# A change to a kernel

A Trainium2 kernel in raw Bass. Each change is traced through the code before it is run; then its result is given, and at the end why.

## The kernel

This version passes the check below. Parts that the changes do not touch are left out, as marked.

~~~python
from contextlib import ExitStack
import numpy as np
import concourse.bass as bass
from concourse import mybir
F32 = mybir.dt.float32
F32R = mybir.dt.float32r
BF16 = mybir.dt.bfloat16
ALU = mybir.AluOpType
ACT = mybir.ActivationFunctionType
AX = mybir.AxisListType
B, S, E = 2, 1024, 128
TOK = B * S
P = 128
H, HD = 16, 8
HQ = 4
NQUAD = H // HQ
NIT = B * NQUAD
HP = P // HQ
KB = S // P
GW = 512
NG = TOK // GW
NPART = 3
# ... lines 23 to 36 left out
class Sems:
    def __init__(self, nc, ctx):
        self.nc, self.ctx = nc, ctx
    def __call__(self, name):
        return self.ctx.enter_context(self.nc.semaphore(name))
# ... lines 42 to 44 left out
def sbuf(nc, ctx):
    return lambda name, shape, dt: ctx.enter_context(nc.sbuf_tensor(name, shape, dt))
def psum(nc, ctx):
    return lambda name, width=GW: ctx.enter_context(nc.psum_tensor(name, [P, width], F32))
# ... lines 49 to 51 left out
        sb, pb, sem = sbuf(nc, ctx), psum(nc, ctx), Sems(nc, ctx)
        Wq, Wk = sb("p0_Wq", [P, P], F32), sb("p0_Wk", [P, P], F32)
        Hs = sb("p0_Hs", [P, ROWS], F32)
        square = sb("p0_square", [P, 2, TOK], F32)
        k2 = sb("p0_k2", [P, TOK], F32)
        rest = sb("p0_rest", [P, 2, TOK], F32)
        part = sb("p0_part", [P, 2, NPART, TOK], BF16)
# ... lines 59 to 61 left out
        (loaded, proj_ready, squared, k2_done, norm_ready, part1, rest_done, part2, part3, norm_step, norm3, stored) = (
            sem(f"p0_{n}") for n in ("loaded", "proj_ready", "squared", "k2_done", "norm_ready", "part1", "rest_done",
                                     "part2", "part3", "norm_step", "norm3", "stored"))
        def grp(g):
            return slice(g * GW, (g + 1) * GW)
        with nc.Block() as block:
            @block.sync
            def _(sp):
                sp.dma_start(Wq[:], wq).then_inc(loaded, 16)
                sp.dma_start(Wk[:], wk).then_inc(loaded, 16)
                sp.dma_start(Hs[:], headsel).then_inc(loaded, 16)
                for g in range(NG):
                    for m, (dst, copies) in enumerate(((QS, NPART), (KS, NPART + 2))):
                        for i, written in enumerate((part1, part2, part3)):
                            sp.wait_ge(written, g * 2 + m + 1)
                            for at in range(i, copies, NPART):
                                sp.dma_start(dst[:, at, :, grp(g)], part[:, m, i, grp(g)]).then_inc(stored, 16)
                    sp.wait_ge(norm_step, g * 3 + 3)
                    sp.wait_ge(norm3, g + 1)
                    sp.dma_start(QN[:, :, grp(g)], npart[0:H, :, grp(g)]).then_inc(stored, 16)
                    sp.dma_start(KN[:, :, grp(g)], npart[ROWS:ROWS + H, :, grp(g)]).then_inc(stored, 16)
                sp.wait_ge(stored, NG * (NPART + NPART + 2 + 2) * 16)
# ... lines 84 to 104 left out
            def _(act):
                for g in range(NG):
                    for m, ps in enumerate((psQ, psK)):
                        act.wait_ge(proj_ready, g * 2 + m + 1)
                        nc.scalar.activation(part[:, m, 0, grp(g)], ps[g % 2][:], ACT.Copy, scale=(1.0, -2.0)[m]).then_inc(part1, 1)
                        nc.scalar.activation(square[:, m, grp(g)], ps[g % 2][:], ACT.Square).then_inc(squared, 1)
                    for m in range(2):
                        act.wait_ge(rest_done, g * 2 + m + 1)
                        nc.scalar.activation(part[:, m, 1, grp(g)], rest[:, m, grp(g)], ACT.Copy).then_inc(part2, 1)
            @block.vector
            def _(dve):
                for g in range(NG):
                    dve.wait_ge(squared, g * 2 + 1)
                    nc.vector.tensor_tensor(rest[:, 0, grp(g)], psQ[g % 2][:], part[:, 0, 0, grp(g)], ALU.subtract).then_inc(rest_done, 1)
                    dve.wait_ge(squared, g * 2 + 2)
                    nc.vector.tensor_scalar(k2[:, grp(g)], psK[g % 2][:], -2.0, None, ALU.mult).then_inc(k2_done, 1)
                    dve.wait_ge(k2_done, g + 1)
                    nc.vector.tensor_tensor(rest[:, 1, grp(g)], k2[:, grp(g)], part[:, 1, 0, grp(g)], ALU.subtract).then_inc(rest_done, 1)
                    dve.wait_ge(norm_ready, g * 2 + 2)
                    norm = psN[g % 2][0:2 * ROWS, :]
                    nc.vector.tensor_copy(npart[:, 0, grp(g)], norm).then_inc(norm_step, 1)
                    dve.wait_ge(norm_step, g * 3 + 1)
                    nc.vector.tensor_tensor(nrest[:, grp(g)], norm, npart[:, 0, grp(g)], ALU.subtract).then_inc(norm_step, 1)
                    dve.wait_ge(norm_step, g * 3 + 2)
                    nc.vector.tensor_copy(npart[:, 1, grp(g)], nrest[:, grp(g)]).then_inc(norm_step, 1)
            @block.gpsimd
            def _(pool):
                for g in range(NG):
                    for m in range(2):
                        pool.wait_ge(part2, g * 2 + m + 1)
                        nc.gpsimd.tensor_tensor(part[:, m, 2, grp(g)], rest[:, m, grp(g)], part[:, m, 1, grp(g)],
                                                ALU.subtract).then_inc(part3, 1)
                    pool.wait_ge(norm_step, g * 3 + 3)
                    nc.gpsimd.tensor_tensor(npart[:, 2, grp(g)], nrest[:, grp(g)], npart[:, 1, grp(g)], ALU.subtract).then_inc(norm3, 1)
# ... lines 139 to 146 left out
def attention_l0(nc, x_dram, wv, gamma, QS, KS, QN, KN, OC, kept, load_ahead):
    NT = len(TILES0)
    RING, LAG = 3, 2
# ... lines 150 to 152 left out
    with ExitStack() as ctx:
        sb, pb, sem = sbuf(nc, ctx), psum(nc, ctx), Sems(nc, ctx)
        QP = [sb(f"a0_QP{s}", [P, HQ, S], BF16) for s in range(2)]
        KP = [sb(f"a0_KP{s}", [P, HQ, S], BF16) for s in range(2)]
        XB = [sb(f"a0_XB{s}", [P, S], F32) for s in range(2)]
        WV = [sb(f"a0_WV{s}", [P, P], F32) for s in range(2)]
        V = [sb(f"a0_V{s}", [P, S], F32) for s in range(2)]
        PR = [sb(f"a0_PR{T}", [P, HQ, S], F32) for T in range(NT)]
        OALL = sb("a0_OALL", [P, NIT, S], F32)
        gam, ng, lo, hi = (sb(f"a0_{n}", [P, H], F32) for n in ("gam", "ng", "lo", "hi"))
        ring = [pb(f"a0_ring{r}", S) for r in range(RING)]
        OUT = pb("a0_OUT", S)
# ... lines 165 to 167 left out
        ring_filled, ring_read, clamped, masked, pv_done, out_read = (
            sem(n) for n in ("ring_filled", "ring_read", "clamped", "masked", "pv_done", "out_read"))
# ... lines 170 to 176 left out
        with nc.Block() as block:
# ... lines 178 to 181 left out
                def load(it):
                    b, q, s = it // NQUAD, it % NQUAD, it % 2
                    tok, heads = slice(b * S, (b + 1) * S), slice(q * HQ, (q + 1) * HQ)
                    got = pack_loaded[s]
                    for r in range(NPART):
                        rows = slice(r, PAIRS, NPART)
                        sp.dma_start(QP[s][rows], QS[heads, :, :, tok].rearrange("h i d t -> (i d) h t")).then_inc(got, 16)
                        sp.dma_start(KP[s][rows], KS[heads, r:r + 3, :, tok].rearrange("h i d t -> (i d) h t")).then_inc(got, 16)
                    sp.dma_start(QP[s][PAIRS:PAIRS + 3], QN[heads, :, tok].rearrange("h i t -> i h t")).then_inc(got, 16)
                    sp.dma_start(KP[s][ONES_ROW:ONES_ROW + 3], KN[heads, :, tok].rearrange("h i t -> i h t")).then_inc(got, 16)
                    sp.dma_start(XB[s][:], x_dram[:, tok]).then_inc(got, 16)
                    sp.dma_start(WV[s][:], wv[q]).then_inc(got, 16)
# ... lines 194 to 210 left out
            def _(pool):
                set_slot(pool, nc.gpsimd, 1)
                def mask(it, T, s):
                    for j in range(HQ):
                        pool.wait_ge(clamped, it * (NT * HQ) + (T * HQ + j + 1))
                        pool.nop(nofuse=True)
                        for kb, c0, n in TILES0[T]:
                            d = PR[T][:, j, c0 + n - P:c0 + n]
                            last = nc.gpsimd.affine_select(out=d, in_=d, compare_op=ALU.is_gt, fill=0.0, base=0,
                                                           pattern=[[-1, P]], channel_multiplier=1)
                        last.then_inc(masked, 1)
                with pool.Fori(0, NIT // 2) as k:
                    for s in range(2):
                        for T in range(NT):
                            mask(k * 2 + s, T, s)
            @block.tensor
            def _(pe):
# ... lines 228 to 244 left out
                def weigh(it, T, s, quarter):
# ... lines 246 to 250 left out
                    for kb, c0, w in TILES0[T]:
                        for a, b in pieces(0, w, GW // 2):
# ... lines 253 to 255 left out
                            for j in range(HQ):
                                rows = slice(j * HP, (j + 1) * HP)
                                last = nc.tensor.matmul(OUT[rows, a:b], V[s][:, kb * P + j * HP:kb * P + (j + 1) * HP],
# ... lines 259 to 287 left out
            def _(act):
                act.wait_ge(gamma_ready, 3)
                def pair(it, b_quad, s, first):
# ... lines 291 to 294 left out
                    for T in range(NT):
                        for j in range(HQ):
# ... lines 297 to 302 left out
                            nc.scalar.activation(PR[T][:, j, 0:WIDTH0[T]], ring[n % RING][:, 0:WIDTH0[T]],
                                                 ACT.Exp, scale=ng[:, head]).then_inc(ring_read, 1)
# ... lines 305 to 310 left out
            def _(dve):
                set_slot(dve, nc.vector, 0)
                dve.wait_ge(gamma_loaded, 16)
                nc.vector.tensor_scalar(ng[:], gam[:], -1.0 / float(np.sqrt(HD)), None, ALU.mult).then_inc(gamma_ready, 1)
                nc.vector.tensor_scalar(lo[:], gam[:], 0.0, None, ALU.is_lt).then_inc(gamma_ready, 1)
                dve.wait_ge(gamma_ready, 2)
                nc.vector.tensor_scalar(hi[:], lo[:], 3.0e38, 1.0, ALU.mult, ALU.add).then_inc(gamma_ready, 1)
# ... lines 318 to 324 left out
                def copy_out(it):
                    dve.wait_ge(pv_done, it * NT + NT)
                    o = OALL[:, bass.ds(it, 1), :] if not isinstance(it, int) else OALL[:, it, :]
                    nc.vector.tensor_copy(o, OUT[:]).then_inc(out_read, 1)
                def pair(it, b_quad, s, first):
                    for T in range(NT):
                        clamp(it, T, s, b_quad)
                        if T == 1 and not first:
                            copy_out(it - 1)
                pair(0, 0, 0, True)
                pair(1, 1, 1, False)
                with dve.Fori(1, NIT // 2) as k:
                    for s in range(2):
# ... lines 338 to 362 stand in the diff
            return t[:, g * GW:(g + 1) * GW]
        with nc.Block() as block:
            @block.sync
            def _(sp):
                if load_ahead is not None:
                    load_ahead(sp)
                if out is not None:
                    for g in range(NG):
                        sp.wait_ge(done, base + g + 1)
                        sp.dma_start(grp(out, g), grp(X, g)).then_inc(stored, 16)
# ... lines 373 to 437 stand in the diff
        sb, pb, sem = sbuf(nc, ctx), psum(nc, ctx), Sems(nc, ctx)
        W = sb("r0_W", [P, NE0], F32)
        bias = sb("r0_bias", [P, NE0], F32)
        tri = sb("r0_tri", [P, NGRP, NGRP], F32)
# ... lines 442 to 452 left out
        loaded, logits, scored, step, turned, copied, kept, stored = (
            sem(f"r0_{n}") for n in ("loaded", "logits", "scored", "step", "turned", "copied", "kept", "stored"))
        with nc.Block() as block:
            @block.sync
            def _(sp):
                sp.dma_start(W[:], gate_w).then_inc(loaded, 16)
                sp.dma_start(bias[:], gate_bias.partition_broadcast(P)).then_inc(loaded, 16)
                sp.dma_start(tri[:], earlier.partition_broadcast(P)).then_inc(loaded, 16)
                for g in range(NG):
                    sp.wait_ge(kept, g + 1)
                    sp.dma_start(routing[:, g * GW:(g + 1) * GW], RT[:, g * GW:(g + 1) * GW]).then_inc(stored, 16)
                sp.wait_ge(stored, 16 * NG)
            @block.tensor
            def _(pe):
                pe.wait_ge(loaded, 48)
                for t in range(NT_TOK):
                    last = nc.tensor.matmul(psL[:, t * NE0:(t + 1) * NE0], X[:, t * P:(t + 1) * P], W[:],
                                            start=True, stop=True)
                last.then_inc(logits, 1)
                pe.wait_ge(copied, 1)
                for t in range(NT_TOK):
                    last = nc.tensor.transpose(psT[t // 4][0:NE0, (t % 4) * P:(t % 4 + 1) * P], rw[:, t], consts["ident"][:])
                    if t % 4 == 3:
                        last.then_inc(turned, 1)
            @block.scalar
            def _(act):
                act.wait_ge(logits, 1)
                nc.scalar.activation(sc[:].rearrange("p t e -> p (t e)"), psL[:], ACT.Sigmoid).then_inc(scored, 1)
            @block.vector
            def _(dve):
# ... lines 483 to 527 left out
def experts_l0(nc, X, Y, routing, w_chunks):
    NW = 3
    NH = 4
# ... lines 531 to 543 left out
    with ExitStack() as ctx:
        sb, pb, sem = sbuf(nc, ctx), psum(nc, ctx), Sems(nc, ctx)
        XH, XL = sb("e0_XH", [P, TOK], F32R), sb("e0_XL", [P, TOK], F32R)
        RAW = [sb(f"e0_RAW{s}", [P, 3, P], F32) for s in range(NW)]
# ... lines 548 to 551 left out
        T = [sb(f"e0_T{s}", [P, GW], F32) for s in range(2)]
# ... lines 553 to 565 left out
        def grp(g):
            return slice(g * GW, (g + 1) * GW)
# ... lines 568 to 570 left out
                def load(c):
                    sp.dma_start(RAW[c % NW][:], w_chunks[c]).then_inc(w_loaded[c % NW], 16)
# ... lines 573 to 696 left out
def project_l1(nc, X, t, mp, late, PR, QS, KS):
    NV = 4
    with ExitStack() as ctx:
        sb, pb, sem = sbuf(nc, ctx), psum(nc, ctx), Sems(nc, ctx)
        W, DEC = t["W"], t["DEC"]
        lat, rest = PR[0:DL + 1, 2].rearrange("p j c -> p (j c)"), PR[:, 0:2].rearrange("p s w c -> p w s c")
        loaded, dec_loaded, first_stored, stored = (t[n] for n in ("loaded", "dec_loaded", "first_stored", "stored"))
        kv = sb("p1_kv", [P, TOK], F32)
        val = sb("p1_val", [P, NV, 2, GW], F32)
        early = sb("p1_early", [P, NV, NPART, S], BF16)
# ... lines 707 to 711 left out
        def grp(g):
            return slice(g * GW, (g + 1) * GW)
        def part(g, w, i):
            return (early, late)[g // 2][:, w, i, g % 2 * GW:(g % 2 + 1) * GW]
        with nc.Block() as block:
# ... lines 717 to 788 left out
            def _(dve):
                dve.wait_ge(dec_loaded, 16)
                for g in range(NG):
                    pos = slice((g % 2) * GW, (g % 2 + 1) * GW)
                    for w in range(NV + 1):
                        if w < NV:
                            if w % 2 == 0:
                                dve.wait_ge(k_ready if w else q_ready, g + 1)
                            src = (psQ if w < 2 else psK)[g % 2]
# ... lines 798 to 805 left out
            def _(pool):
                nc.gpsimd.memset(lat[DL:DL + 1, :], 1.0).then_inc(ones_set, 1)
                pool.wait_ge(ones_set, 1)
                for g in range(2):
                    for w in range(NV):
                        pool.wait_ge(part2, g * NV + w + 1)
                        nc.gpsimd.tensor_tensor(part(g, w, 2), rest[:, w, g % 2], part(g, w, 1), ALU.subtract).then_inc(part3, 1)
NHALF = 2 * NIT
NPR = 3
VC = HD + 1
VW = H * VC
# ... lines 817 to 822 left out
def ahead_l1_attention(nc, ctx, a):
    sb, sem = sbuf(nc, ctx), Sems(nc, ctx)
    return dict(
        W={n: sb(f"p1_{n}", list(a[n].shape), F32) for n in ("wq", "wk", "wv", "down", "upk")},
        WV=sb("p1_WV", [DL + 1, VW], F32), DEC=sb("p1_DEC", [P, 4, S], F32), COR=sb("a1_COR", [P, 2 * S - P], F32),
        ID=sb("a1_ID", [P, P], BF16),
        loaded=sem("p1_loaded"), dec_loaded=sem("p1_dec_loaded"), cor_loaded=sem("cor_loaded"),
        first_stored=sem("p1_first_stored"), stored=[sem(f"p1_stored{b}") for b in range(B)])
def load_ahead_l1_attention(sp, t, a):
    for n, w in t["W"].items():
        sp.dma_start(w[:], a[n]).then_inc(t["loaded"], 16)
    sp.dma_start(t["WV"][:], a["upv"]).then_inc(t["loaded"], 16)
    sp.dma_start(t["DEC"][:], a["decays"].partition_broadcast(P)).then_inc(t["dec_loaded"], 16)
    sp.dma_start(t["COR"][:], a["correct"]).then_inc(t["cor_loaded"], 16)
    sp.dma_start(t["ID"][:], a["ident16"]).then_inc(t["cor_loaded"], 16)
class MaxPacks:
    Q_LOADS, K_LOADS = 8 * 16, 12 * 16
    def __init__(self, nc, ctx, QS, KS):
        sb, sem = sbuf(nc, ctx), Sems(nc, ctx)
        self.QS, self.KS = QS, KS
        self.Q = [sb(f"a1_QM{s}", [P, 2, 2, S], BF16) for s in range(2)]
        self.K = [sb(f"a1_KM{s}", [P, 2, 2, GW], BF16) for s in range(2)]
        self.q_loaded = [sem(f"qm_loaded{s}") for s in range(2)]
        self.k_loaded = [sem(f"km_loaded{s}") for s in range(2)]
    def load_q(self, eng, it):
        b, q, s = it // NQUAD, it % NQUAD, it % 2
        for g in GROUPS:
            heads = slice(q * HQ + g // 2 * 2, q * HQ + g // 2 * 2 + 2)
            for r in range(2):
                rows = slice(g * MROWS + r, (g + 1) * MROWS, 2)
                eng.dma_start(self.Q[s][rows].rearrange("r h a t -> r (h a) t"), self.QS[heads, :, 0:2, :, b * S:(b + 1) * S].rearrange("h a i d t -> (i d) (h a) t"))\
                    .then_inc(self.q_loaded[s], 16)
    def load_k(self, eng, it):
        b, q, s = it // NQUAD, it % NQUAD, it % 2
        for g in GROUPS:
            heads = slice(q * HQ + g // 2 * 2, q * HQ + g // 2 * 2 + 2)
            tok = slice(b * S + g % 2 * GW, b * S + (g % 2 + 1) * GW)
            r0 = g * MROWS
            eng.dma_start(self.K[s][r0:r0 + MROWS:2].rearrange("r h a t -> r (h a) t"), self.KS[heads, :, 0:2, :, tok].rearrange("h a i d t -> (i d) (h a) t"))\
                .then_inc(self.k_loaded[s], 16)
# ... lines 863 to 869 stand in the diff
    NTILE = HQ * KB // 2
    NMAX = NHALF * NTILE
    LEAD = NTILE + 6
    NGROUP = NHALF * NT
# ... lines 874 to 876 left out
    FILL = GW // VW
    NFILL = -(-B * KB // FILL)
# ... lines 879 to 885 left out
    def tile_slot(m):
        return m + sum(tiles_until_turn(h) <= m for h in range(NHALF))
# ... lines 888 to 902 left out
    with ExitStack() as ctx:
        sb, pb, sem = sbuf(nc, ctx), psum(nc, ctx), Sems(nc, ctx)
        QP = [sb(f"a1_QP{s}", [PAIRS + 2, 2, HQ, 2, GW], BF16) for s in range(2)]
        KP = [sb(f"a1_KP{s}", [PAIRS + 2, HQ, 2, S], BF16) for s in range(2)]
        COR, ID, WV, stored = (t[n] for n in ("COR", "ID", "WV", "stored"))
        V = sb("a1_V", [P, B * KB, VW], F32)
        lat, rest = PR[0:DL + 1, 2].rearrange("p j c -> p (j c)"), PR[:, 0:2].rearrange("p s w c -> p w s c")
        junk = sb("a1_junk", [P, 2, S], BF16)
        OST = [sb(f"a1_OST{s}", [P, GW], F32) for s in range(2)]
        SPREAD = sb("a1_SPREAD", [P, 2, GW], F32)
        SUM, INV = ([sb(f"a1_{n}{s}", [HQ * HD, SC], F32) for s in range(2)] for n in ("SUM", "INV"))
# ... lines 914 to 922 stand in the diff
            "out_stored", "out_fetched", "inverse_stored", "inverse_spread"))
        ones_loaded, out_clear, s_filled, s_read, m_filled, m_read, masked, pv_done, out_read, neg_done, m_rows, inverse_done, scaled, mid_done, low_done, v_ready, v_kept = (
            sem(n) for n in ("ones_loaded", "out_clear", "s_filled", "s_read", "m_filled", "m_read", "masked", "pv_done", "out_read",
                             "neg_done", "m_rows", "inverse_done", "scaled", "mid_done", "low_done", "v_ready", "v_kept"))
        def load_pack_q(eng, it):
            b, q, s = it // NQUAD, it % NQUAD, it % 2
# ... lines 929 to 945 left out
        with nc.Block() as block:
            @block.sync
            def _(sp):
                def max_rows(h):
                    s = h // 2 % 2
                    sp.wait_ge(m_read, turn_slots[h] + 1)
                    for i in range(2):
                        sp.dma_start(QP[s][PAIRS + i:PAIRS + i + 1, h % 2].rearrange("p j a t -> p (j a t)"), MT[:, i, :]).then_inc(m_rows, 16)
                def store(h):
                    sp.wait_ge(out_read, h + 1)
# ... lines 956 to 969 left out
                def spread_inverse(h):
                    rows, tok = out_place(h)
                    sp.wait_ge(inverse_stored[h % 2], (h // 2 + 1) * 16)
                    sp.dma_start(SPREAD[rows, h % 2], RD[h].unsqueeze(1).to_broadcast([HQ, HD, GW])).then_inc(inverse_spread[h % 2], 16)
# ... lines 974 to 1043 left out
            def _(pe):
# ... lines 1045 to 1047 left out
                def max_tile(m):
# ... lines 1049 to 1056 left out
                    for var in (1, 0):
                        for half in range(2):
                            a, b = (half * GW, min(cut, (half + 1) * GW)) if var else (max(cut, half * GW), (half + 1) * GW)
                            if a < b:
                                rows = slice((2 * (j // 2) + half) * MROWS, (2 * (j // 2) + half + 1) * MROWS)
                                last = nc.tensor.matmul(mring[k % 2][:, a:b], mp.Q[s][rows, j % 2, var, row * P:(row + 1) * P],
                                                        mp.K[s][rows, j % 2, var, a - half * GW:b - half * GW], start=True, stop=True)
                    last.then_inc(m_filled, 1)
                def turn(h):
# ... lines 1066 to 1068 left out
                    for part in range(2):
                        last = nc.tensor.transpose(mring[k % 2][0:2 * NTILE, part * GW:part * GW + P // 2].bitcast(BF16),
# ... lines 1071 to 1078 left out
                def scores(g, j):
# ... lines 1080 to 1087 left out
                    for a, b, kb, var in segments(T, h % 2):
                        last = nc.tensor.matmul(ring[n % NRING][:, a - h % 2 * GW:b - h % 2 * GW],
# ... lines 1090 to 1093 left out
                def weigh(g):
# ... lines 1095 to 1102 left out
                    for a, b, kb, var in segments(T, h % 2):
                        a, b = a - h % 2 * GW, b - h % 2 * GW
                        for j in range(HQ):
                            v0 = (q * HQ + j) * VC
                            last = nc.tensor.matmul(OUT[j * HP:j * HP + VC, a:b], V[:, b0 + kb, v0:v0 + VC],
                                                    PR[:, g % NPR, j, a:b], start=(T == 0), stop=(T == NT - 1), skip_group_check=True)
                    last.then_inc(pv_done, 1)
                def values(f):
                    if f >= NRING:
                        pe.wait_ge(v_kept, f - NRING + 1)
                    for n in range(f * FILL, min(f * FILL + FILL, B * KB)):
                        last = nc.tensor.matmul(ring[f % NRING][:, n % FILL * VW:(n % FILL + 1) * VW], lat[:, n * P:(n + 1) * P], WV[:],
                                                start=True, stop=True)
                    last.then_inc(v_ready, 1)
# ... lines 1117 to 1133 left out
                for g in range(NGROUP + LAG):
                    if g < NGROUP:
                        for j in range(HQ - 1):
                            scores(g, j)
                        maxima(g)
# ... lines 1139 to 1144 stand in the diff
                    act.wait_ge(pv_done, (h + 1) * NT)
                    if h >= 2:
                        act.wait_ge(out_stored[h % 2], h // 2 * 16)
                    nc.scalar.activation(OST[h % 2][:], OUT[:], ACT.Copy).then_inc(out_read, 1)
                def keep_values(f):
                    n = min(FILL, B * KB - f * FILL)
                    act.wait_ge(v_ready, f + 1)
                    nc.scalar.activation(V[:, f * FILL:f * FILL + n].rearrange("p n c -> p (n c)"), ring[f % NRING][:, 0:n * VW], ACT.Copy).then_inc(v_kept, 1)
                for n in range(8):
                    w, half = n % 4, n // 4
                    nc.scalar.activation(late[:, w, 1, half * GW:(half + 1) * GW], rest[:, w, half], ACT.Copy).then_inc(mid_done, 1)
# ... lines 1156 to 1158 left out
                for g in range(NGROUP):
                    for j in range(HQ):
                        n = g * HQ + j
                        act.wait_ge(s_filled, n + 1)
                        if j == 0 and g >= NPR:
                            act.wait_ge(pv_done, g - NPR + 1)
                        nc.scalar.activation(PR[:, g % NPR, j, :], ring[n % NRING][:], ACT.Exp).then_inc(s_read, 1)
# ... lines 1166 to 1171 stand in the diff
                    h, i, k = m // NTILE, m % NTILE, tile_slot(m)
                    row, at = h % 2 * 4 + i // HQ, MAX_ORDER[i % HQ] * 4 + i // HQ
                    dve.wait_ge(m_filled, k + 1)
                    c = S - P - row * P
                    nc.vector.tensor_tensor_reduce(out=junk[:, i % 2, :], in0=mring[k % 2][:], in1=COR[:, c:c + S], scale=1.0,
                                                   scalar=-3.0e38, op0=ALU.mult, op1=ALU.max,
                                                   accum_out=top[h % 2][:, at:at + 1]).then_inc(m_read, 1)
                def negate(h):
                    dve.wait_ge(m_read, tile_slot((h + 1) * NTILE - 1) + 1)
                    tops = top[h % 2][:].rearrange("p (j r) -> p j r", j=HQ)
                    high, low = (neg_part[:, i, :].rearrange("p (j a r) -> p j a r", j=HQ, a=2) for i in range(2))
                    nc.vector.tensor_scalar(high, tops.unsqueeze(2).to_broadcast([P, HQ, 2, NTILE // HQ]), -1.0, None, ALU.mult).then_inc(neg_done, 1)
                    dve.wait_ge(neg_done, 3 * h + 1)
                    for a in range(2):
                        nc.vector.scalar_tensor_tensor(low[:, :, a], tops, -1.0, high[:, :, a], ALU.mult, ALU.subtract).then_inc(neg_done, 1)
                def keep_rows(h):
# ... lines 1188 to 1192 left out
                    nc.vector.tensor_copy(MT[:], turned).then_inc(m_read, 1)
                def invert(h):
                    dve.wait_ge(out_fetched[h % 2], (h // 2 + 1) * 32)
                    nc.vector.reciprocal(INV[h % 2][:], SUM[h % 2][:]).then_inc(inverse_done, 1)
                def scale(h):
# ... lines 1198 to 1230 left out
def ahead_l1(nc, ctx):
    sb, sem = sbuf(nc, ctx), Sems(nc, ctx)
    return dict(
        W=sb("r1_W", [P, NE1], F32), tri=sb("r1_tri", [P, NE1, NE1], F32),
        RAW=[sb(f"e1_RAW{s}", [P, 2, HID], F32) for s in range(2)],
        BF=sb("e1_BF", [P, NX1 * CH1], F32), BP=sb("e1_BP", [P, NX1], F32),
        route_loaded=sem("r1_loaded"), bias_loaded=sem("bias_loaded"), w_loaded=[sem(f"w_loaded{s}") for s in range(2)])
def load_ahead_l1(sp, t, a):
    sp.dma_start(t["W"][:], a["wr"]).then_inc(t["route_loaded"], 16)
    sp.dma_start(t["tri"][:], a["earlier"].partition_broadcast(P)).then_inc(t["route_loaded"], 16)
    for e in range(2):
        sp.dma_start(t["RAW"][e][:], a["w_experts"][e]).then_inc(t["w_loaded"][e], 16)
    sp.dma_start(t["BF"][:], a["bias_fc"]).then_inc(t["bias_loaded"], 16)
    sp.dma_start(t["BP"][:], a["bias_proj"]).then_inc(t["bias_loaded"], 16)
def experts_l1(nc, X, Y, t, consts, gates_dram, w_experts):
# ... lines 1246 to 1248 left out
    NF, NH, ND = 3, 4, 4
    TURN_AT = 28
    LATE = 31
    with ExitStack() as ctx:
        sb, pb, sem = sbuf(nc, ctx), psum(nc, ctx), Sems(nc, ctx)
        W, tri, RAW, BF, BP = (t[n] for n in ("W", "tri", "RAW", "BF", "BP"))
# ... lines 1255 to 1277 left out
        def grp(g):
            return slice(g * GW, (g + 1) * GW)
# ... lines 1280 to 1283 left out
        with nc.Block() as block:
# ... lines 1285 to 1305 left out
            def _(pool):
                for e in range(NX1):
                    s = e % 2
                    pool.wait_ge(w_loaded[s], (e // 2 + 1) * 16)
                    if e >= 2:
                        pool.wait_ge(down_done, (e - 1) * SE)
                    nc.gpsimd.tensor_copy(WH[s][:], RAW[s][:]).then_inc(w_split[s], 1)
                    pool.wait_ge(w_split[s], (e // 2) * 5 + 1)
                    for k in range(2):
                        for c in range(0, HID, 2 * P):
                            nc.gpsimd.tensor_tensor(WL[s][:, k, c:c + 2 * P], RAW[s][:, k, c:c + 2 * P],
                                                    WH[s][:, k, c:c + 2 * P].bitcast(F32), ALU.subtract).then_inc(w_split[s], 1)
# ... lines 1318 to 1346 left out
                        last = nc.tensor.matmul(psR[g * G1:(g + 1) * G1, (m % 4) * P:(m % 4 + 1) * P], gates[:, m], consts["ident"][:],
                                                start=True, stop=True)
# ... lines 1349 to 1386 left out
            def _(dve):
# ... lines 1388 to 1415 left out
                def add(u):
# ... lines 1417 to 1455 left out
                v.tensor_tensor(gates[:, :, 0:NE1], pr[:], wide(sm[:]), ALU.mult).then_inc(copied, 1)
# ... lines 1457 to 1474 left out
def build(nc, a, out):
    q0 = nc.dram_tensor("q0_parts", (H, NPART, HD, TOK), BF16).ap()
    k0 = nc.dram_tensor("k0_parts", (H, NPART + 2, HD, TOK), BF16).ap()
    qn0 = nc.dram_tensor("q0_norm_parts", (H, NPART, TOK), BF16).ap()
    kn0 = nc.dram_tensor("k0_norm_parts", (H, NPART, TOK), BF16).ap()
    row = TOK + 2 * P
    q1 = nc.dram_tensor("q1_parts", (H, 2, NPART, HD, row), BF16).ap()
    k1 = nc.dram_tensor("k1_parts", (H, 2, NPART, HD, row), BF16).ap()
    o1 = nc.dram_tensor("o1_sums", (NHALF, P, GW), F32).ap()
    r1 = nc.dram_tensor("o1_inverse", (NHALF, HQ, GW), F32).ap()
    gates1 = nc.dram_tensor("gates1", (NE1, TOK), F32).ap()
    routing0 = nc.dram_tensor("routing0", (NE0, TOK), F32).ap()
# ... lines 1487 to 1512 stand in the diff
            Y = sbuf(nc, part)("Y_m0", [P, TOK], F32)
            route_l0(nc, X, a["gate_w"], a["gate_bias"], a["earlier"], consts, routing0)
# ... lines 1515 to 1536 stand in the diff
    from concourse.bass_utils import run_bass_kernel_spmd
    w = {n: np.asarray(v) for n, v in inputs.items()}
    def by_quad(m):
        o = np.zeros((NQUAD, m.shape[0], HQ, HP), m.dtype)
        o[..., :HD] = m.reshape(m.shape[0], NQUAD, HQ, HD).transpose(1, 0, 2, 3)
        return o.reshape(NQUAD, m.shape[0], P)
    def with_sums(m):
        o = np.zeros((DL + 1, H, VC), m.dtype)
# ... lines 1545 to 1555 left out
    first = np.concatenate([w["L1_ffn_Wfc_s"][None], w["L1_ffn_Wfc"]])
    second = np.concatenate([w["L1_ffn_Wproj_s"][None], w["L1_ffn_Wproj"]])
    second = second.reshape(NE1 + 1, CH1, P, P).transpose(0, 2, 1, 3).reshape(NE1 + 1, P, HID)
    bias_fc = np.concatenate([w["L1_ffn_bfc_s"][None], w["L1_ffn_bfc"]]).reshape(-1, P).T
    bias_proj = np.concatenate([w["L1_ffn_bproj_s"][None], w["L1_ffn_bproj"]]).T
    pos = DECAY * (np.arange(S) - S // 2)
    scale = E ** -0.5
    decays = np.stack([scale * np.exp(pos), scale * np.exp(-pos), np.exp(-pos), np.exp(pos)])
    correct = np.ones((P, 2 * S - P))
    row, col = np.arange(P)[:, None], np.arange(P)[None, :]
    correct[:, S - P:S] = np.exp(-2 * DECAY * np.maximum(col - row, 0))
# ... lines 1567 to 1583 stand in the diff
    arrays = {f"in_{n}": np.ascontiguousarray(v) for n, v in arrays.items()}
    nc = bacc.Bacc("TRN2", target_bir_lowering=False, num_devices=1)
    aps = {n[3:]: nc.dram_tensor(n, v.shape, mybir.dt.from_np(v.dtype), kind="ExternalInput").ap() for n, v in arrays.items()}
    out = nc.dram_tensor("out_xT", (P, TOK), F32, kind="ExternalOutput").ap()
    build(nc, aps, out)
    r = run_bass_kernel_spmd(nc, [arrays], core_ids=[0])
    return r.results[0]["out_xT"].T.reshape(B, S, E)
~~~

## The check

Each version is built for the chip and then run in the instruction-level simulator with its race detector on. The run must end, and the outputs must be finite and agree with the reference within bounds. A version can fail by a data race, a semaphore race, a deadlock, NaN or inf, wrong values, a read of memory that it has not written, or a refusal by the build. The simulator fills memory that was never written with NaN and refuses most reads of bytes that still belong to an earlier tile.

## Change 1, to the kernel above

~~~diff
--- before.py
+++ after.py
@@ -338,25 +338,23 @@
                         pair(k * 2 + s, (k % 2) * 2 + s, s, False)
                 copy_out(NIT - 1)
 def norm_signals(sem):
-    return {n: sem(f"norm_{n}") for n in ("mean", "centred", "squared", "variance", "dev", "inv", "spread", "done",
-                                          "delta", "y_ready")}
-def add_and_norm(nc, name, X, Y, consts, signals, turn, W=None, OC=None, ready=None, out=None, load_ahead=None):
-    mean_of = consts["mean_of"]
+    return {n: sem(f"norm_{n}") for n in ("centred", "squared", "variance", "kept", "dev", "inv", "spread", "done")}
+def normalise(nc, name, X, consts, signals, turn, Y=None, update=None, C=None, out=None, load_ahead=None):
     TG = GW // P
     with ExitStack() as ctx:
         sb, pb, sem = sbuf(nc, ctx), psum(nc, ctx), Sems(nc, ctx)
         base = turn * NG
-        C = [sb(f"{name}_C{g}", [P, GW], F32) for g in range(NG)]
         Q = [sb(f"{name}_Q{g}", [P, GW], F32) for g in range(NG)]
+        CS = [sb(f"{name}_CS{g}", [P, GW], F32) for g in range(NG)]
         dev_of = sb(f"{name}_dev_of", [P, NG, TG], F32)
         inv_of = sb(f"{name}_inv_of", [P, NG, TG], F32)
-        first = [pb(f"{name}_mean{g}") for g in range(NG)]
+        warm = sb(f"{name}_warm", [P, 1], F32)
+        begun = C is not None
+        if not begun:
+            C = [pb(f"{name}_C{g}") for g in range(NG)]
         scale = [pb(f"{name}_scale{g}") for g in range(NG)]
-        mean, centred, squared, variance, dev, inv, spread, done = (
-            signals[n] for n in ("mean", "centred", "squared", "variance", "dev", "inv", "spread", "done"))
-        if W is not None:
-            delta, y_ready = (signals[n] for n in ("delta", "y_ready"))
-            with_terms = turn // 2
+        centred, squared, variance, kept, dev, inv, spread, done = (
+            signals[n] for n in ("centred", "squared", "variance", "kept", "dev", "inv", "spread", "done"))
         if out is not None:
             stored = sem(f"{name}_stored")
         def grp(t, g):
@@ -373,65 +371,82 @@
                     sp.wait_ge(stored, 16 * NG)
             @block.tensor
             def _(pe):
+                def variance_of(g):
+                    pe.wait_ge(squared, base + g + 1)
+                    for t in range(TG):
+                        last = nc.tensor.matmul(scale[g][:, t:t + 1], Q[g][:, t * P:(t + 1) * P], consts["mean_of"][:],
+                                                start=True, stop=True)
+                    last.then_inc(variance, 1)
                 def spread_inverse(g):
                     pe.wait_ge(inv, base + g + 1)
                     for t in range(TG):
                         last = nc.tensor.matmul(scale[g][:, t * P:(t + 1) * P], inv_of[:, g, t:t + 1].to_broadcast([P, P]),
                                                 consts["ident"][:], start=True, stop=True)
                     last.then_inc(spread, 1)
-                if W is not None:
+                if update is None:
                     for g in range(NG):
-                        for arrived, count in ready(g):
+                        nc.tensor.matmul(C[g][:], consts["centre"][:], grp(Y, g), start=True, stop=True).then_inc(centred, 1)
+                else:
+                    if not begun:
+                        update.centre_weights(pe, scale[NG - 1])
+                        for g in range(NG):
+                            nc.tensor.matmul(C[g][:], consts["centre"][:], grp(X, g), start=True, stop=False, skip_group_check=True)
+                    pe.wait_ge(update.weights_kept, 1)
+                    for g in range(NG):
+                        for arrived, count in update.ready(g):
                             pe.wait_ge(arrived, count)
-                        nc.tensor.matmul(first[g][:], W[:], grp(OC, g), start=True, stop=True).then_inc(delta, 1)
-                for g in range(NG):
-                    if W is not None:
-                        pe.wait_ge(y_ready, with_terms * NG + g + 1)
-                    nc.tensor.matmul(first[g][:], mean_of[:], grp(Y, g), start=True, stop=True).then_inc(mean, 1)
-                for g in range(NG):
-                    pe.wait_ge(squared, base + g + 1)
-                    for t in range(TG):
-                        last = nc.tensor.matmul(scale[g][:, t:t + 1], Q[g][:, t * P:(t + 1) * P], mean_of[:, 0:1],
-                                                start=True, stop=True)
-                    last.then_inc(variance, 1)
-                    if g:
-                        spread_inverse(g - 1)
+                        nc.tensor.matmul(C[g][:], update.centred_weights[:], grp(update.OC, g), start=False, stop=True,
+                                         skip_group_check=True).then_inc(centred, 1)
+                variance_of(0)
+                for g in range(1, NG):
+                    variance_of(g)
+                    spread_inverse(g - 1)
                 spread_inverse(NG - 1)
+            @block.scalar
+            def _(act):
+                nc.scalar.activation(warm[:], consts["eps"][:], ACT.Sqrt)
+                if update is not None and not begun:
+                    update.keep_weights(act, scale[NG - 1])
+                for g in range(NG):
+                    act.wait_ge(centred, base + g + 1)
+                    nc.scalar.activation(Q[g][:], C[g][:], ACT.Square).then_inc(squared, 1)
+                for g in range(NG):
+                    act.wait_ge(variance, base + g + 1)
+                    nc.scalar.activation(dev_of[:, g], scale[g][:, 0:TG], ACT.Sqrt, bias=consts["eps"][:]).then_inc(dev, 1)
             @block.vector
             def _(dve):
-                if W is not None:
-                    for g in range(NG):
-                        dve.wait_ge(delta, with_terms * NG + g + 1)
-                        nc.vector.tensor_tensor(grp(Y, g), grp(X, g), first[g][:], ALU.add).then_inc(y_ready, 1)
-                    dve.wait_ge(y_ready, (with_terms + 1) * NG)
-                def centre(g):
-                    dve.wait_ge(mean, base + g + 1)
-                    nc.vector.tensor_tensor(C[g][:], grp(Y, g), first[g][:], ALU.subtract).then_inc(centred, 1)
                 def invert(g):
                     dve.wait_ge(dev, base + g + 1)
                     nc.vector.reciprocal(inv_of[:, g], dev_of[:, g]).then_inc(inv, 1)
-                centre(0)
-                centre(1)
-                for g in range(NG):
+                def rescale(g):
+                    dve.wait_ge(spread, base + g + 1)
+                    dve.wait_ge(kept, base + g + 1)
+                    nc.vector.tensor_tensor(grp(X, g), CS[g][:], scale[g][:], ALU.mult).then_inc(done, 1)
+                for g in range(NG):
+                    dve.wait_ge(centred, base + g + 1)
+                    nc.vector.tensor_copy(CS[g][:], C[g][:]).then_inc(kept, 1)
+                invert(0)
+                for g in range(1, NG):
                     invert(g)
-                    if g + 2 < NG:
-                        centre(g + 2)
-                    dve.wait_ge(spread, base + g + 1)
-                    nc.vector.tensor_tensor(grp(X, g), C[g][:], scale[g][:], ALU.mult).then_inc(done, 1)
+                    rescale(g - 1)
+                rescale(NG - 1)
                 dve.wait_ge(done, base + NG)
-            @block.scalar
-            def _(act):
-                def square(g):
-                    act.wait_ge(centred, base + g + 1)
-                    nc.scalar.activation(Q[g][:], C[g][:], ACT.Square).then_inc(squared, 1)
-                square(0)
-                for g in range(NG):
-                    if g + 1 < NG and g < 1:
-                        square(g + 1)
-                    act.wait_ge(variance, base + g + 1)
-                    nc.scalar.activation(dev_of[:, g], scale[g][:, 0:TG], ACT.Sqrt, bias=consts["eps"][:]).then_inc(dev, 1)
-                    if g + 2 < NG:
-                        square(g + 2)
+class OutputProduct:
+    def __init__(self, nc, ctx, name, consts, OC, ready):
+        sb, sem = sbuf(nc, ctx), Sems(nc, ctx)
+        self.nc, self.consts, self.OC, self.ready = nc, consts, OC, ready
+        self.turned_weights = sb(f"WOT{name}", [P, P], F32)
+        self.centred_weights = sb(f"WOC{name}", [P, P], F32)
+        self.loaded, self.weights_centred, self.weights_kept = (sem(f"wo{name}_{n}") for n in ("loaded", "centred", "kept"))
+    def load(self, sp, src):
+        sp.dma_start(self.turned_weights[:], src).then_inc(self.loaded, 16)
+    def centre_weights(self, pe, bank):
+        pe.wait_ge(self.loaded, 16)
+        self.nc.tensor.matmul(bank[:, 0:P], self.turned_weights[:], self.consts["centre"][:], start=True, stop=True)\
+            .then_inc(self.weights_centred, 1)
+    def keep_weights(self, act, bank):
+        act.wait_ge(self.weights_centred, 1)
+        self.nc.scalar.activation(self.centred_weights[:], bank[:, 0:P], ACT.Copy).then_inc(self.weights_kept, 1)
 NT_TOK = TOK // P
 def route_l0(nc, X, gate_w, gate_bias, earlier, consts, routing):
     with ExitStack() as ctx:
@@ -863,7 +878,7 @@
             for i in range(2):
                 eng.dma_start(self.K[s][r0 + 1 + i * 2 * HD:r0 + (i + 1) * 2 * HD:2].rearrange("r h a t -> r (h a) t"), self.KS[heads, :, 1 - i, :, tok].rearrange("h a d t -> d (h a) t"))\
                     .then_inc(self.k_loaded[s], 16)
-def attention_l1(nc, t, mp, late, PR, ones16, QS, KS, OD, RD, OC):
+def attention_l1(nc, t, mp, late, PR, ones16, QS, KS, OD, RD, OC, X, consts, C, output):
     NT = KB + 1
     LAG = 2
     NRING = 3
@@ -914,9 +929,9 @@
         top = [sb(f"a1_top{s}", [P, NTILE], F32) for s in range(2)]
         neg_part = sb("a1_neg_part", [P, 2, 2 * NTILE], BF16)
         MT = sb("a1_MT", [2 * NTILE, 2, P], BF16)
-        ring = [pb(f"a1_ring{r}") for r in range(NRING)]
+        ring = C[0:NRING]
         mring = [pb(f"a1_mring{r}", S) for r in range(2)]
-        OUT = pb("a1_OUT")
+        OUT = C[NRING]
         pack_loaded = [sem(f"pack_loaded{s}") for s in range(2)]
         cor_loaded = t["cor_loaded"]
         out_stored, out_fetched, inverse_stored, inverse_spread = ([sem(f"{n}{half}") for half in range(2)] for n in (
@@ -1139,6 +1154,15 @@
                         scores(g, HQ - 1)
                     if g >= LAG:
                         weigh(g - LAG)
+                pe.wait_ge(m_read, tile_slot(NMAX - 1) + 2)
+                output.centre_weights(pe, mring[0])
+                pe.wait_ge(s_read, NGROUP * HQ)
+                for g in range(NG):
+                    if g == NRING:
+                        pe.wait_ge(out_read, NHALF)
+                    nc.tensor.matmul(C[g][:], consts["centre"][:], X[:, g * GW:(g + 1) * GW], start=True, stop=False, skip_group_check=True)
+                for _ in range(30):
+                    nc.tensor.matmul(mring[1][:, 0:GW], ID[:], ID[:].unsqueeze(1).to_broadcast([P, GW // P, P]), start=True, stop=True)
             @block.scalar
             def _(act):
                 def copy_out(h):
@@ -1166,6 +1190,7 @@
                     if g % NT == LAG - 1 and g >= NT:
                         copy_out(g // NT - 1)
                 copy_out(NHALF - 1)
+                output.keep_weights(act, mring[0])
             @block.vector
             def _(dve):
                 def take_max(m):
@@ -1487,26 +1512,27 @@
     with ExitStack() as ctx:
         sb = sbuf(nc, ctx)
         X = sb("X", [P, TOK], F32)
-        mean_of, ident = sb("mean_of", [P, P], F32), sb("ident", [P, P], F32)
+        mean_of, ident, centre = sb("mean_of", [P, 1], F32), sb("ident", [P, P], F32), sb("centre", [P, P], F32)
         eps = sb("eps", [P, 1], F32)
-        consts = dict(mean_of=mean_of, ident=ident, eps=eps)
+        consts = dict(mean_of=mean_of, ident=ident, centre=centre, eps=eps)
         loaded = Sems(nc, ctx)("x_loaded")
         signals = norm_signals(Sems(nc, ctx))
         with nc.Block() as block:
             @block.sync
             def _(sp):
-                for tile, src in ((X, a["xT"]), (mean_of, a["mean_of"]), (ident, a["ident"]), (eps, a["eps"])):
+                for tile, src in ((X, a["xT"]), (mean_of, a["mean_of"]), (ident, a["ident"]), (centre, a["centre"]), (eps, a["eps"])):
                     sp.dma_start(tile[:], src).then_inc(loaded, 16)
-                sp.wait_ge(loaded, 64)
+                sp.wait_ge(loaded, 80)
         project_l0(nc, X, a["wq0"], a["wk0"], a["head_sum"], q0, k0, qn0, kn0)
         with ExitStack() as part:
-            OC, WO = sbuf(nc, part)("OC0", [P, TOK], F32), sbuf(nc, part)("WO0", [P, P], F32)
-            wo_loaded, kept = Sems(nc, part)("wo0_loaded"), [Sems(nc, part)(f"out0_kept{b}") for b in range(B)]
+            OC = sbuf(nc, part)("OC0", [P, TOK], F32)
+            kept = [Sems(nc, part)(f"out0_kept{b}") for b in range(B)]
+            output0 = OutputProduct(nc, part, "0", consts, OC, lambda g: ((kept[g // 2], NQUAD * HQ * 16),))
             attention_l0(nc, a["xT"], a["wv0"], a["gamma"], q0, k0, qn0, kn0, OC, kept,
-                         lambda sp: sp.dma_start(WO[:], a["wo0"]).then_inc(wo_loaded, 16))
-            Y = sbuf(nc, part)("Y_a0", [P, TOK], F32)
-            add_and_norm(nc, "n0a", X, Y, consts, signals, 0, WO, OC, lambda g: ((wo_loaded, 16), (kept[g // 2], NQUAD * HQ * 16)))
-        OC1, WO1, wo1_loaded = sb("OC1", [P, TOK], F32), sb("WO1", [P, P], F32), Sems(nc, ctx)("wo1_loaded")
+                         lambda sp: output0.load(sp, a["wo0"]))
+            normalise(nc, "n0a", X, consts, signals, 0, update=output0)
+        OC1 = sb("OC1", [P, TOK], F32)
+        output1 = OutputProduct(nc, ctx, "1", consts, OC1, lambda g: ())
         attention = ExitStack()
         consts1 = ahead_l1_attention(nc, attention, a)
         with ExitStack() as part:
@@ -1515,22 +1541,22 @@
             experts_l0(nc, X, Y, routing0, a["w_chunks"])
             def load_ahead(sp):
                 load_ahead_l1_attention(sp, consts1, a)
-                sp.dma_start(WO1[:], a["wo1"]).then_inc(wo1_loaded, 16)
-            add_and_norm(nc, "n0m", X, Y, consts, signals, 1, load_ahead=load_ahead)
+                output1.load(sp, a["wo1"])
+            normalise(nc, "n0m", X, consts, signals, 1, Y=Y, load_ahead=load_ahead)
         with ExitStack() as moe:
+            banks = ExitStack()
             with attention as part:
                 packs = MaxPacks(nc, part, q1, k1)
                 late, PR = sbuf(nc, part)("p1_late", [P, 4, NPART, S], BF16), sbuf(nc, part)("a1_PR", [P, NPR, HQ, GW], F32)
                 project_l1(nc, X, consts1, packs, late, PR, q1, k1)
-                attention_l1(nc, consts1, packs, late, PR, a["ones16"], q1, k1, o1, r1, OC1)
+                C1 = [psum(nc, banks)(f"n1a_C{g}") for g in range(NG)]
+                attention_l1(nc, consts1, packs, late, PR, a["ones16"], q1, k1, o1, r1, OC1, X, consts, C1, output1)
             early = ahead_l1(nc, moe)
-            with ExitStack() as part:
-                Y = sbuf(nc, part)("Y_a1", [P, TOK], F32)
-                add_and_norm(nc, "n1a", X, Y, consts, signals, 2, WO1, OC1, lambda g: ((wo1_loaded, 16),),
-                             load_ahead=lambda sp: load_ahead_l1(sp, early, a))
+            with banks:
+                normalise(nc, "n1a", X, consts, signals, 2, update=output1, C=C1, load_ahead=lambda sp: load_ahead_l1(sp, early, a))
             Y = sbuf(nc, moe)("Y_m1", [P, TOK], F32)
             experts_l1(nc, X, Y, early, consts, gates1, a["w_experts"])
-            add_and_norm(nc, "n1m", X, Y, consts, signals, 3, out=out)
+            normalise(nc, "n1m", X, consts, signals, 3, Y=Y, out=out)
 def kernel(**inputs):
     import concourse.bacc as bacc
     import ml_dtypes
@@ -1567,17 +1593,18 @@
     arrays = {
         "xT": w["L0_attn_q"].reshape(TOK, E).T,
         "wq0": w["L0_attn_Wq"], "wk0": w["L0_attn_Wk"], "wv0": by_quad(w["L0_attn_Wv"]),
-        "wo0": w["L0_attn_Wo"], "gamma": w["L0_attn_gamma"],
+        "wo0": w["L0_attn_Wo"].T, "gamma": w["L0_attn_gamma"],
         "head_sum": np.repeat(np.eye(H, 32), HD, 0).astype(np.float32),
         "gate_w": w["L0_ffn_gate_w"].T, "gate_bias": w["L0_ffn_gate_bias"],
         "earlier": np.tril(np.ones((NGRP, NGRP)), -1).astype(np.float32),
         "w_chunks": np.stack([gate, up, down], 2),
         "wq": w["L1_attn_W_q"], "wk": w["L1_attn_W_k"], "wv": w["L1_attn_W_v"], "down": w["L1_attn_W_down_kv"],
         "upk": w["L1_attn_W_up_k"], "upv": with_sums(w["L1_attn_W_up_v"]),
-        "wo1": w["L1_attn_W_o"], "decays": decays.astype(np.float32),
+        "wo1": w["L1_attn_W_o"].T, "decays": decays.astype(np.float32),
         "correct": correct.astype(np.float32), "ident16": np.eye(P).astype(ml_dtypes.bfloat16),
         "ones16": np.ones((2, 2 * HQ * S), ml_dtypes.bfloat16),
-        "ident": np.eye(P).astype(np.float32), "mean_of": np.full((P, P), 1 / E, np.float32),
+        "ident": np.eye(P).astype(np.float32), "mean_of": np.full((P, 1), 1 / E, np.float32),
+        "centre": (np.eye(P) - 1 / E).astype(np.float32),
         "eps": np.full((P, 1), EPS, np.float32), "wr": w["L1_ffn_Wr"],
         "w_experts": np.stack([first, second], 2), "bias_fc": bias_fc, "bias_proj": bias_proj,
     }
~~~

### Trace

1. Hunks in order.
 - `normalise` replaces `add_and_norm`. PSUM is `C[g]` (4 banks, or passed in) plus `scale[g]` (4 banks). SBUF is `Q`, `CS`, `dev_of`, `inv_of`, `warm`. The `mean`, `delta` and `y_ready` signals go, and `kept` arrives.
 - Its PE, ACT and DVE bodies are rewritten.
 - `OutputProduct` holds `turned_weights`, `centred_weights` and three semaphores.
 - `attention_l1` takes `X, consts, C, output`. `ring` becomes `C[0:3]` and `OUT` becomes `C[3]`. PE gets a tail that starts the next product and runs 30 warming matmuls, and ACT gets `keep_weights`.
 - `build` adds the `centre` load (count 80), `banks`/`C1`, and drops `Y_a0` and `Y_a1`.
 - Host arrays: `wo0`/`wo1` transposed, `mean_of` [P,1], `centre` added.

2. Algebra. `centre_weights` gives `turned_weights.T @ centre` = Wo·M, with M = I − 1/E. The later matmul gives (Wo·M).T @ OC = M·Woᵀ·OC, as M is symmetric. `centre` on X gives M·X, and the sum is the centred X + delta. The Y form gives M·Y. The variance matmul takes `mean_of[:]`, [P,1] of 1/128, into column t. The values agree with the old form.

3. Loads. `loaded` counts five DMAs of 16, which is 80, and the wait says 80. `output0.load` runs inside attention_l0 and `output1.load` in n0m. Both are met by `pe.wait_ge(self.loaded, 16)` before `turned_weights` is read.

4. Space. PSUM in `normalise` is 4 + 4 = 8 banks. In `attention_l1`, C is 4 and `mring` is 2 × 2 banks, so 8. `mring` is freed before n1a's `scale` is made. For SBUF in `attention_l1`, a sum of the printed tensors is X 8192, constants 1032, OC1 8192, WOT1+WOC1 1024, `WV`+`DEC`+`COR`+`ID` 24896, packs 24576, `late`+`PR` 49152, QP+KP 65536, V 9216, `junk`+OST+SPREAD 12288, `top`+`neg_part`+MT 1024. That is 205128 bytes. The `W` weights and SUM/INV have widths that are not printed. The limit is about 212992 and growth is about 516 bytes, so no overflow can be shown. In `normalise`, Q + CS replaces C + Q at equal size.

5. The tail of `attention_l1`. Does PE overwrite a bank still in use? `m_read` gets NMAX tile increments plus one per turn. The last turn must follow tile NMAX−1, so `tile_slot(NMAX - 1) + 2` = NMAX − 1 + (NHALF − 1) + 2 = NMAX + NHALF, the full count. All DVE reads of `mring` are then done. C[0..2] wait for `s_read` at NGROUP·HQ, every Exp. C[3], formerly OUT, waits for `out_read` at NHALF. ACT reaches the final `copy_out` after all `weigh` calls, which PE has already issued, so no cycle forms. The warming matmuls write `mring[1]`, while ACT reads `mring[0][:, 0:P]`: another bank. This tail is ordered.

6. Accumulation across blocks. `C[g]` is written with `start=True, stop=False` over 128 partitions and 512 columns, which leaves every bit set. The next PE write into that bank is the `start=False` matmul, which adds. In n0a the same pair runs within one block. `scale[3]` is lent to the weights: PE writes it, ACT reads it, and `pe.wait_ge(update.weights_kept, 1)` stands before `variance_of(3)` writes it again. Closed.

7. `scale[g]` in the main chain. PE writes columns and increments `variance`. ACT reads and increments `dev`. DVE inverts into SBUF and increments `inv`. PE overwrites after `inv`, then `spread`, and DVE reads. Each step waits on the one before, so one engine at a time touches the bank.

8. `C[g]` after `centred`. Who reads it? ACT: `act.wait_ge(centred, base + g + 1)` then `activation(Q[g][:], C[g][:], ACT.Square)`. DVE: `dve.wait_ge(centred, base + g + 1)` then `tensor_copy(CS[g][:], C[g][:])`. Take n0a, base 0, g = 0. PE's third matmul kind raises `centred` to 1. ACT has already done `warm` and `keep_weights`, since PE waited for `weights_kept`, and DVE has nothing ahead of it. Both waits pass on the same increment, and both engines stream all 512 columns of one bank on all 128 partitions.

9. Does any line order the pair? ACT increments `squared`, which only PE awaits. DVE increments `kept`, which only DVE awaits, in `rescale`. Neither engine waits for the other before its read, so the two reads are unordered for g = 0, and likewise for g = 1, 2, 3 and all four turns. The bytes are only read, so data order alone would not matter. However, the Trainium skill's PSUM page states that two different engines on one bank and quadrant at once raise `PSUM_COLLISION`, a ScalarE read with a VectorE read included, with wrong data mostly returned to the readers.

10. Did the removed form have this? There only DVE read `first[g]`, and ACT squared the SBUF copy `C[g]`. In `project_l0`, DVE needs only `part1` for its data, yet waits for `squared`, after ACT's second read of `psQ`. That keeps the two engines apart on the bank. The new code drops that separation.

11. Other places. `rescale(g)` waits for `spread` and `kept`. X group g is overwritten only after PE's product on it completed, via `centred`. `centred` rises by 4 a turn, matching `base = turn * NG`. `warm` is written and never read. `ID[:].unsqueeze(1).to_broadcast([P, 4, P])` against a 512-column output has equal element counts.

12. Weighing. Sums, counts, accumulation and bank reuse hold. The one fault found is the simultaneous ACT and DVE read of `C[g]`, released by one increment at the first group of the first `normalise`, so it is met on essentially any schedule. The remaining doubt is whether the detector counts two reads of one bank. The forecast is a PSUM bank conflict.

Verdict before the run: it fails with a data race (chance of passing: 30 in 100).

### Result

The version failed with a data race.

~~~text
PsumBankConflict: PSUM bank conflict (core 0): Activation READ(n0a_C0) and the earlier DVE READ(n0a_C0) both use PSUM bank 0, partitions 0-31, and nothing orders them: the earlier instruction is DVE instruction #200 and engine Activation is only synchronized with DVE instructions through #199.
Prior Instruction I-2732 : DVE TensorCopy wait:S[norm_centred]>=1 out=[dt.float32@n0a_CS0_set:[[512, 128], [1, 512]]] in=[dt.float32@n0a_C0_set:[[512, 128], [1, 512]]]  update:S[norm_kept]++1
Current Instruction I-2714 : ACT Activation wait:S[norm_centred]>=1 out=[dt.float32@n0a_Q0_set:[[512, 128], [1, 512]]] in=[dt.float32@n0a_C0_set:[[512, 128], [1, 512]], 0, 1, 0] func=ActivationFunctionType.Square  update:S[norm_squared]++1
~~~

## Trying a fix

Steps 8 and 9 already found it: DVE instruction #200, the `tensor_copy` into `n0a_CS0`, and the Activation `Square` into `n0a_Q0` both wait only for `norm_centred` >= 1 and read `n0a_C0`, bank 0. DVE must wait for `squared`, which ACT raises after its read.

~~~diff
--- before.py
+++ after.py
@@ -424,5 +424,5 @@
                     nc.vector.tensor_tensor(grp(X, g), CS[g][:], scale[g][:], ALU.mult).then_inc(done, 1)
                 for g in range(NG):
-                    dve.wait_ge(centred, base + g + 1)
+                    dve.wait_ge(squared, base + g + 1)
                     nc.vector.tensor_copy(CS[g][:], C[g][:]).then_inc(kept, 1)
                 invert(0)
~~~

`squared` rises four times a turn, so `base + g + 1` names ACT's read of the same `C[g]`, and that read itself follows PE's `centred`. ACT needs nothing from DVE before its four squares, so no cycle forms. The `scale[g]` chain stays ordered through `dev`, `inv` and `spread`. No space or count changes. The remaining risk is a fault in the later turns or the new tail of `attention_l1`, which the first stop hid. Chance of passing: 86 in 100.

The patched version passed the check.

The run confirms that waiting for `squared` removes the conflict, and no later turn or tail line raised another; the patched version was not run on a chip. It cures the fault: each `C[g]` copy now follows ACT's read of that bank. It gives up the overlap of the square and the copy within one group. The rest of the change stays, and the printed lines show no other place to mend.

## Why change 1 failed

The deciding rule is on the Trainium skill's PSUM page: two engines may not be in one bank and quadrant at once, two reads included. In the earlier kernel `C[g]` was an SBUF tile and DVE alone read the PSUM tile `first[g]`, which protected the same Square line. By that page a chip would be harmed too: `PSUM_COLLISION`, with colliding readers mostly getting wrong data (not run).

The trace in hindsight. Steps 8 and 9 hold and reached the cause.

Step 4 has a false count: "`top`+`neg_part`+MT 1024". With NTILE = 16 these are 128 + 128 + 512 = 768 bytes, so the sum is 204872, not 205128. Its conclusion, that no overflow can be shown, stands.

Step 5's full count for `m_read` rests on `tiles_until_turn`, whose definition is left out.

The result settles step 12's doubt: the checker does count two reads of one bank. The patched version differs from the failing one only in this wait, so the tail, accumulation and space met no objection in its run.

To carry over. When a change moves a tile from SBUF into PSUM, list every engine that reads or writes its bank, and check that each pair of accesses by different engines to one bank and quadrant is ordered. A shared wait on the producer does not order two readers.
